# A change to a kernel

A Trainium2 kernel in raw Bass. Each change is traced through the code before it is run; then its result is given, and at the end why.

## The inputs

From the reference program:

~~~python
kernel_name = 'mk_prb_d1_jaxref_r2_8697a6'
~~~

The reference program's inputs, by name, type and shape:

~~~text
L0_attn_x: float32 [4, 1024, 1024]
L0_attn_Wq: float32 [1024, 1024]
L0_attn_bq: float32 [1024]
L0_attn_Wk: float32 [1024, 1024]
L0_attn_bk: float32 [1024]
L0_attn_Wv: float32 [1024, 1024]
L0_attn_bv: float32 [1024]
L0_attn_Wg: float32 [1024, 1024]
L0_attn_bg: float32 [1024]
L0_attn_Wo: float32 [1024, 1024]
L0_attn_bo: float32 [1024]
L0_attn_gn_w: float32 [1024]
L0_attn_gn_b: float32 [1024]
L0_attn_decay: float32 [16]
L0_ffn_weight: float32 [1024, 1024]
L0_ffn_bias: float32 [1024]
L0_ffn_x_tensor_scale: float32 []
~~~

## The kernel

This version passes the check below. Parts that the changes do not touch are left out, as marked.

~~~python
from contextlib import ExitStack
import numpy as np
import concourse.bass as bass
from concourse import mybir
F32 = mybir.dt.float32
F16 = mybir.dt.float16
BF16 = mybir.dt.bfloat16
I32 = mybir.dt.int32
# ... lines 9 to 15 stand in the diff
HEADS = 16
HD = E // HEADS
PAIRS = HEADS // 2
KT = E // P
HK = KT // 2
GROUP = 512
CH = GROUP // P
GROUPS = BATCH * SEQ // GROUP
VW = HD + 1
SUB = 64
# ... lines 26 to 33 left out
MATS = ("k", "v", "q", "g")
SLICES = 2 * len(MATS)
BATCHES = PAIRS // 2 + 1
# ... lines 37 to 41 left out
START, FIRST, SECOND, MIDDLE, TAIL = range(5)
BODIES = (0, CH, CH, CH * (GROUPS - 2), CH)
PER = {
# ... lines 45 to 50 left out
    "attn_full": (1, 2, 2, 2, 0), "gstats": (0, 2, 2, 2, 0), "within": (0, 2, 2, 2, 0), "normed": (1, 2, 2, 2, 0),
    "gated": (1, 2, 2, 2, 0), "y_ready": (1, 2, 2, 2, 0),
    "xn_ready": (4, 1, 1, 1, 0), "xq_ready": (1, 1, 1, 1, 0),
    "xhi_ready": (8, 1, 1, 1, 0), "xlo_ready": (1, 1, 1, 1, 0), "xT_full": (8, 0, 0, 0, 0), "xnT_ready": (8, 0, 0, 0, 0),
    "f_max": (1, 2, 0, 0, 0),
    "res_biased": (0, 0, 1, 1, 1), "out_ready": (0, 0, 1, 1, 1), "late_full": (0, 0, 0, 0, 2), "late_added": (0, 0, 0, 0, 2), "late_ready": (1, 0, 0, 0, 1),
    "xqf_ready": (0, 0, 2, 0, 0), "xqf_moved": (1, 0, 2, 0, 0), "f_loaded": (0, 2, 2, 0, 0),
    "xq_moved": (1, 1, 1, 1, 0), "x_moved": (1, 2, 2, 2, 0),
# ... lines 59 to 65 stand in the diff
PRIMED_ACT = ("mm0_free", "mm1_free", "t0_free", "t1_free", "normed")
PRIMED_DVE = ("probs_ready", "xq_ready", "f_max", "late_ready")
PRIMED_POOL = ("gated", "y_ready", "xlo_ready")
PRIMED_SP = ("out_stored", "late_stored", "xq_moved", "xqf_moved", "x_moved")
PRIMED = PRIMED_PE + PRIMED_ACT + PRIMED_DVE + PRIMED_POOL + PRIMED_SP
def at(name, phase, body, k):
    unit = 16 if name in DMA else 1
    if phase == START:
        return ((name in PRIMED) + k) * unit
    base = PER[name][START] + sum(PER[name][f] * BODIES[f] for f in range(FIRST, phase))
    return body * (PER[name][phase] * unit) + (base + k) * unit
# ... lines 77 to 82 left out
def run_phase(eng, phase, body):
# ... lines 84 to 90 left out
    else:
        group = {SECOND: 1, TAIL: GROUPS}[phase]
        with eng.Fori(0, BODIES[phase]) as i:
            body(phase, i, group % 2, i, group)
def build(nc, a):
    with ExitStack() as ctx:
        def sb(name, shape, dt=F32):
            return ctx.enter_context(nc.sbuf_tensor(name, shape, dt))
        def bank(name):
            return ctx.enter_context(nc.psum_tensor(name, [P, GROUP], F32))
        xnT = sb("xnT", [P, 2, 2, KT, GROUP], F16)
        yT = sb("yT", [P, 2, 2, PAIRS, GROUP], F16)
        wo = sb("wo", [P, 2, KT, E], F16)
        wf = sb("wf", [P, KT, E], BF16)
        wring = sb("wring", [P, 4, 2, KT, P], F16)
# ... lines 106 to 111 stand in the diff
        lam = sb("lam", [P, PAIRS])
        out_bias = sb("out_bias", [P, E])
        cols = sb("cols", [P, 7])
        maxs = sb("maxs", [P, 53])
        alls = sb("alls", [P, 53])
        found = sb("found", [P, BATCHES, 2, 7])
        back = sb("back", [P, BATCHES, 2, 7])
        up = sb("up", [P, BATCHES, 2, 7])
        down = sb("down", [P, 4, PAIRS])
        kq_down = sb("kq_down", [P, 2])
        o_found = sb("o_found", [P, 3, KT])
        carry = sb("carry", [P, PAIRS, VW])
# ... lines 124 to 128 left out
        gate = sb("gate", [P, 2, GROUP])
# ... lines 130 to 137 left out
        xt = sb("xt", [P, E])
# ... lines 139 to 147 left out
        EXTRA, FMAX = SLICES * BATCHES, SLICES * BATCHES + 5
        col = lambda i: cols[:, i:i + 1]
        extra_max = lambda i: alls[:, EXTRA + i:EXTRA + i + 1]
        x_r6, w_ts, w_r6, ffn_scale, out_scale, y_gain, y_least = (col(i) for i in range(7))
        const = {name: consts[:, first:first + n] for name, (first, n) in CONSTS.items()}
        ident, ages, causal, pos, dec_h, dec_c, left, x_ts = (const[name] for name in (
# ... lines 154 to 157 left out
        mm = [bank("mm0"), bank("mm1")]
        tp = [bank("tp0"), bank("tp1")]
        banks = {"mm0": mm[0], "mm1": mm[1], "t0": tp[0], "t1": tp[1]}
        four = ctx.enter_context(nc.psum_tensor("four", [P, 4, GROUP], F32))
        sc = [four[:, 0], four[:, 1]]
        ao = [four[:, 2], four[:, 3]]
        s = {name: ctx.enter_context(nc.semaphore(name)) for name in PER}
        const_in = ctx.enter_context(nc.semaphore("const_in"))
        bias_in = ctx.enter_context(nc.semaphore("bias_in"))
        raw_in = [ctx.enter_context(nc.semaphore(f"raw_in{c}")) for c in range(SLICES)]
        stored = [ctx.enter_context(nc.semaphore(f"stored{c}")) for c in range(SLICES)]
        bounded = ctx.enter_context(nc.semaphore("bounded"))
        summed = ctx.enter_context(nc.semaphore("summed"))
# ... lines 171 to 177 stand in the diff
        lo_done = ctx.enter_context(nc.semaphore("lo_done"))
        masked = ctx.enter_context(nc.semaphore("masked"))
        ages_scaled = ctx.enter_context(nc.semaphore("ages_scaled"))
        tables = ctx.enter_context(nc.semaphore("tables"))
        x_in = [ctx.enter_context(nc.semaphore(f"x_in{j}")) for j in range(CH)]
        bias_sum = ctx.enter_context(nc.semaphore("bias_sum"))
        pe_turn = ctx.enter_context(nc.semaphore("pe_turn"))
        v_ones = ctx.enter_context(nc.semaphore("v_ones"))
        raw = wf[:].rearrange("p a b -> p (a b)").bitcast(F32), yT[:, 1].rearrange("p a b c -> p (a b c)").bitcast(F32)
        raw = [raw[c // 4][:, c % 4 * E:(c % 4 + 1) * E] for c in range(SLICES)]
        def halves(b, c):
# ... lines 189 to 194 stand in the diff
        late_res = probs[:].rearrange("p a b c -> p (a b c)")
        def increment(bk, k):
            c = k // 2
            if k % 2 == 0:
                return tp[bk][:, c * VW:(c + 1) * VW]
            first = CH * SUB + c % 2 * VW
            return sc[c // 2][:, first:first + VW]
        block = ctx.enter_context(nc.Block())
        def waiter(eng, phase, body):
            return lambda name, k: eng.wait_ge(s[name], at(name, phase, body, k))
        @block.sync
        def _(sp):
            for name in PRIMED_SP:
                sp.sem_inc(s[name], 16)
            def load_raw(b, c):
                if b:
                    sp.wait_ge(lo_done, SLICES * (b - 1) + c + 1)
                src = a["w_o"][c * P:(c + 1) * P, :] if b == BATCHES - 1 else a["w_" + MATS[c % 4]][2 * b + c // 4]
                sp.dma_start(raw[c], src).then_inc(raw_in[c], 16)
            def store_parts(b, c):
                sp.wait_ge(lo_done, SLICES * b + c + 1)
                for r in (0, PAIRS) if b == 0 and c < 4 else (2 * b + c // 4,):
                    sp.dma_start(a["parts"][c % 4, r].rearrange("p (b x) -> p b x", b=2), halves(b, c))\
                      .then_inc(stored[c], 16)
# ... lines 219 to 228 left out
            def body(phase, i, parity, q, group):
                w = waiter(sp, phase, i)
                rows = ds(group * GROUP - GROUP + q * P, P) if phase != FIRST else None
                def load_x(ahead):
                    first = group * GROUP + GROUP + q * P + ahead * P
                    sp.dma_start(xt[:], a["x"][ds(first, P), :]).then_inc(s["x_loaded"], 16)
                def load_f(j):
                    sp.dma_start(ftile[:], a["w_f"][ds(q * (2 * P) + j * P, P), :]).then_inc(s["f_loaded"], 16)
                def load_f_raw(t):
                    if t:
                        sp.wait_ge(s["f_max"], at("f_max", START, 0, t))
# ... lines 240 to 245 left out
                def move_x():
                    sp.dma_start(xqT[:, 1 - parity, ds(q, 1)].rearrange("p a k t -> p (a k) t"), xq[:],
                                 transpose=True).then_inc(s["xq_moved"], 16)
# ... lines 249 to 252 left out
                def load_slice(u, n):
                    w(f"mm{n % 2}_full", mm_use(u, n))
                    if (phase, i, u) == (FIRST, 0, 0):
                        sp.wait_ge(stored[n], 32)
                        sp.wait_ge(lo_done, 4 + n + 1)
                        src, dst = wo[:, :, 4 + n, :], wring[:, n].rearrange("p b k x -> p b (k x)")
                    else:
                        if phase == FIRST:
                            wait_stored(n, q * 2 + u + 1)
                        src = a["parts"][n, ds(q * 2 + u + 1, 1)].rearrange("a p n -> p (a n)")
                        dst = wring[:, n].rearrange("p a b c -> p (a b c)")
                    sp.dma_start(dst, src).then_inc(s["w_" + MATS[n]], 16)
                if phase == TAIL:
# ... lines 266 to 269 left out
                    sp.wait_ge(s["x_loaded"], at("x_loaded", TAIL, 0, 0))
                    sp.dma_start(xt[:], a["out"][ds(q * P, P), :]).then_inc(s["x_loaded"], 16)
                    w("late_ready", 1)
                    sp.dma_start(a["out"][ds(q * P, P), :], xt[:]).then_inc(s["late_stored"], 16)
# ... lines 274 to 276 left out
                if phase == FIRST:
# ... lines 278 to 282 left out
                    def pass_on(slices):
                        for c in slices:
                            if i + 1 < BATCHES - 1:
                                store_parts(i + 1, c)
# ... lines 287 to 308 stand in the diff
                    pass_on(range(4, SLICES))
                    load_slice(1, 2)
                    next_f()
                    load_slice(1, 3)
# ... lines 313 to 315 left out
                if phase == SECOND:
                    w("f_max", 0)
                    load_f(0)
                    load_slice(0, 0)
                    load_slice(0, 1)
                    move_x_parts()
                    load_slice(0, 2)
# ... lines 323 to 336 left out
                for n in range(4):
                    load_slice(0, n)
# ... lines 339 to 341 left out
                for n in range(4):
                    load_slice(1, n)
                w("out_ready", 1)
                sp.dma_start(a["out"][rows, :], res[:]).then_inc(s["out_stored"], 16)
                move_x()
# ... lines 347 to 354 stand in the diff
                sp.wait_ge(s[name], at(name, TAIL, CH, 0))
            sp.wait_ge(s["x_loaded"], at("x_loaded", TAIL, CH, 0))
        @block.gpsimd
        def _(pool):
# ... lines 359 to 361 left out
            nc.gpsimd.tensor_tensor(dmask[:], ages.unsqueeze(1).broadcast_to([P, HEADS, SUB]),
                                    dec_h.unsqueeze(2).broadcast_to([P, HEADS, SUB]), ALU.mult)
# ... lines 364 to 371 stand in the diff
            pool.wait_ge(bias_in, 16 * 2)
            nc.gpsimd.tensor_tensor(out_bias[:], out_bias[:], res[:], ALU.add).then_inc(bias_sum, 1)
            def body(phase, i, parity, q, group):
# ... lines 375 to 379 left out
                def decay_q(u):
                    w("kq_split", 2 * u + 2)
                    factor = qfac[:, ds(q * 2 + u, 1), :].broadcast_to([P, CH, P])
# ... lines 383 to 385 left out
                def gate_y(u):
# ... lines 387 to 389 left out
                    hi, lo = (yT[:, parity, j, ds(q * 2 + u, 1), :].rearrange("p a t -> p (a t)") for j in range(2))
                    nc.gpsimd.tensor_tensor(hi, gn[:], gate[:, u], ALU.mult)
                    nc.gpsimd.tensor_tensor(gate[:, u], gn[:], gate[:, u], ALU.mult).then_inc(s["gated"], 1)
                    w("gated", u + 1)
                    nc.gpsimd.tensor_tensor(lo, gate[:, u], hi, ALU.subtract).then_inc(s["y_ready"], 1)
                def x_lo():
                    w("xhi_ready", 1)
                    nc.gpsimd.tensor_tensor(xhl[:, 1], xt[:], xhl[:, 0], ALU.subtract).then_inc(s["xlo_ready"], 1)
# ... lines 398 to 405 left out
                    return
                split(1, kT[:], kparts)
# ... lines 408 to 417 stand in the diff
                split(4, qT[:, 1], qparts)
                decay_q(1)
                gate_y(0)
                if phase == SECOND:
                    add_biases()
                gate_y(1)
            for phase in (FIRST, SECOND, MIDDLE, TAIL):
                run_phase(pool, phase, body)
        @block.scalar
        def _(act):
# ... lines 428 to 440 left out
            def square(b, slices):
                for c in slices:
                    act.wait_ge(raw_in[c], 16 * (b + 1))
                    if b:
                        act.wait_ge(stored[c], 16 * (b if c >= 4 else b + 1))
                    at_slice = SLICES * b + c
                    nc.scalar.activation(halves(b, c)[:, 0].bitcast(BF16), raw[c], ACT.Square,
                                         accum_out=maxs[:, at_slice:at_slice + 1]).then_inc(bounded, 1)
            def scale_of(b, c):
                return o_up[:, c:c + 1] if b == BATCHES - 1 else up[:, b, c // 4, c % 4:c % 4 + 1]
            def split_hi(b, slices):
                act.wait_ge(scales, b + 2 if b else slices[0] // 4 + 1)
                for c in slices:
                    nc.scalar.activation(halves(b, c)[:, 0], raw[c], ACT.Copy, scale=scale_of(b, c)).then_inc(hi_done, 1)
            w = waiter(act, START, 0)
            square(0, range(0, 4))
# ... lines 457 to 459 left out
            split_hi(0, range(0, 4))
            square(0, range(4, SLICES))
            split_hi(0, range(4, SLICES))
            def body(phase, i, parity, q, group):
# ... lines 464 to 467 left out
                def evacuate(u, n):
                    use = mm_use(u, n)
                    w(f"mm{n % 2}_full", use)
                    dst = (kT[:], vT[:], qT[:, u], gate[:, u])[n]
                    if n == 3:
                        w("y_ready", 0)
                    if n == 0 and u == 1:
                        w("scores_full", 1)
                    if n % 2 == 0:
                        nc.scalar.activation((kparts, None, qparts)[n][:, 0], mm[0][:], ACT.Identity,
                                             bias=bias[:, n, pair(u)], scale=down[:, n, pair(u)])
                    nc.scalar.activation(dst, mm[n % 2][:], ACT.Silu if n == 3 else ACT.Identity,
                                         bias=bias[:, n, pair(u)], scale=down[:, n, pair(u)])\
                      .then_inc(s[f"mm{n % 2}_free"], 1)
                def x_hi():
                    w("x_moved", 0)
                    w("xn_ready", 1)
                    nc.scalar.activation(xhl[:, 0], xt[:], ACT.Copy).then_inc(s["xhi_ready"], 1)
                def decay_k(u):
                    bk, use = uses[f"k{u}"]
                    w(f"t{bk}_full", use)
                    for h in range(2):
                        last = nc.scalar.activation(
                            kn[:, :, h, :], tp[bk][:].rearrange("p (c h d) -> p c h d", c=CH, h=2)[:, :, h, :],
                            ACT.Copy, scale=kfac[:, ds(q * 4 + 2 * u + h, 1)])
                    last.then_inc(s[f"t{bk}_free"], 1)
                def copy_v(u):
                    bk, use = uses[f"v{u}"]
                    w(f"t{bk}_full", use)
                    nc.scalar.activation(v1[:, :, :, 0:HD], tp[bk][:].rearrange("p (c h d) -> p c h d", c=CH, h=2),
                                         ACT.Copy).then_inc(s[f"t{bk}_free"], 1)
                def normalize(u):
                    w("gstats", u + 1)
                    for c in range(CH):
                        for h in range(2):
                            g = h * CH + c
                            last = nc.scalar.activation(
                                work[:, c * P + h * HD:c * P + (h + 1) * HD], ao[h][:, c * VW:c * VW + HD],
                                ACT.Identity, bias=gs[:, 1, g:g + 1], scale=gs[:, 4, g:g + 1])
                    last.then_inc(s["normed"], 1)
                def affine(u, back=0):
                    bk, use = bank_uses(phase)[f"g{u}"]
                    w(f"t{bk}_full", use - 5 * back)
                    w("gated", u - 2 * back)
                    at_pair = ds(q * 2 + 1 + u - 2 * back, 1)
                    nc.scalar.activation(gn[:], tp[bk][:],
                                         ACT.Identity, bias=gnp[:, 1, at_pair], scale=gnp[:, 0, at_pair])\
                      .then_inc(s[f"t{bk}_free"], 1)
# ... lines 516 to 552 stand in the diff
            body(TAIL, 0, 0, 0, GROUPS)
        @block.vector
        def _(dve):
            for name in PRIMED_DVE:
                dve.sem_inc(s[name], 1)
            here = {"phase": START, "body": 0, "n": 0, "scale_n": 0}
            def then(ins):
                here["n"] += 1
                if here["phase"] is None:
                    ins.then_inc(s["scale_step"], 1)
                    dve.wait_ge(s["scale_step"], here["n"])
                else:
                    ins.then_inc(s["step"], 1)
                    dve.wait_ge(s["step"], at("step", here["phase"], here["body"], here["n"]))
# ... lines 567 to 576 left out
            def layernorm(x):
                for h in range(2):
                    last = V.bn_stats(ls[:, 6 * h:6 * h + 6], x[:, h * GROUP:(h + 1) * GROUP])
                then(last)
                V.memset(ls[:, 17:18], 0.0)
                then(V.bn_aggr(ls[:, 12:14], ls[:, 0:12]))
                then(V.tensor_scalar(ls[:, 14:15], ls[:, 13:14], EPS, None, ALU.add))
                rsqrt(ls[:, 15:16], ls[:, 14:15], ls[:, 16:17])
                V.tensor_scalar(x, x, ls[:, 12:13], ls[:, 15:16], ALU.subtract, ALU.mult)\
                 .then_inc(s["xn_ready"], 1)
            def quantize_scales(tile, ts, r6):
                amax, t, e, b, r = (qs[:, j, :] for j in range(5))
                then(V.tensor_reduce(amax, tile[:].rearrange("p (n b) -> p n b", b=BLK), AX_X, ALU.max,
                                     apply_absolute_value=True))
                then(V.tensor_scalar(t, amax, r6, F8_MAX, ALU.mult, ALU.min))
                then(V.tensor_scalar(e.bitcast(I32), t.bitcast(I32), EXP_BITS, None, ALU.bitwise_and))
                then(V.tensor_scalar(e, e, 2.0 ** -6, 1.5 * 2.0 ** 20, ALU.max, ALU.mult))
                then(V.tensor_tensor(t, t, e, ALU.add))
                then(V.tensor_tensor(b, t, e, ALU.subtract))
                then(V.scalar_tensor_tensor(r, b, 0.0, b, ALU.is_equal, ALU.add))
                then(V.tensor_scalar(r, r, ts, None, ALU.mult))
                then(V.reciprocal(r, r))
            def half(tile, h):
                return tile[:, h * GROUP:(h + 1) * GROUP]
            def quantize_half(tile, h, out=xq, done="xq_ready"):
# ... lines 602 to 609 left out
                last = V.tensor_tensor(blocks(half(out, h)), blocks(xa[:]), b, ALU.mult)
                if h:
                    last.then_inc(s[done], 1)
                else:
                    then(last)
            def x_lo(t, j):
                w("xhi_ready", 2 * t + j + 1)
                parts = (xnT[:, 0, i, j * HK:(j + 1) * HK, t * P:(t + 1) * P] for i in range(2))
                hi, lo = parts
                V.tensor_tensor(lo, x_banks[2 * t + j][:].rearrange("p (k t) -> p k t", k=HK), hi, ALU.subtract)\
                 .then_inc(s["xnT_ready"], 1)
            def in_scales(work_of):
                saved = dict(here)
                here.update(phase=None, n=saved["scale_n"])
                work_of()
                n = here["n"]
                here.update(saved)
                here["scale_n"] = n
            def roots(z, sums, number):
                dve.wait_ge(summed, number)
# ... lines 630 to 677 left out
            def split_lo(b, slices):
                for c in slices:
                    dve.wait_ge(hi_done, SLICES * b + c + 1)
                    scale = o_up[:, c:c + 1] if b == BATCHES - 1 else up[:, b, c // 4, c % 4:c % 4 + 1]
                    part = halves(b, c)
                    V.scalar_tensor_tensor(part[:, 1], raw[c], scale, part[:, 0], ALU.mult, ALU.subtract)\
                     .then_inc(lo_done, 1)
            stats = gst[:].rearrange("p a b -> p (a b)")
            mv = ls[:, 0:2 * CH].rearrange("p (t x) -> p t x", x=2)
            var, y, t4 = (ls[:, 8 + 4 * j:12 + 4 * j] for j in range(3))
            dve.wait_ge(const_in, 16)
# ... lines 689 to 695 stand in the diff
            then(V.tensor_scalar(x_r6, x_ts, F4_MAX, None, ALU.mult))
            then(V.reciprocal(x_r6, x_r6))
            for t in range(CH):
                dve.wait_ge(x_in[t], 16)
                for h in range(2):
                    last = V.bn_stats(stats[:, 12 * t + 6 * h:12 * t + 6 * h + 6], xs[t][:, h * GROUP:(h + 1) * GROUP])
            then(last)
            V.memset(ls[:, 19:20], 0.0)
# ... lines 704 to 716 stand in the diff
            dve.wait_ge(tables, 1)
            then(V.tensor_scalar(kfac[:], kfac[:], HD ** -0.5, None, ALU.mult))
            for t in range(CH):
                for j in range(2):
                    x_lo(t, j)
                if t == 1:
                    dve.wait_ge(masked, 1)
                    in_scales(lambda: slice_scales(0, slice(0, 1), 1))
            split_lo(0, range(0, 4))
            in_scales(lambda: slice_scales(0, slice(1, 2), 2))
# ... lines 727 to 735 stand in the diff
                then(V.reciprocal(w_r6, w_r6))
            def body(phase, i, parity, q, group):
                w = waiter(dve, phase, i)
                enter(phase, i)
                uses = bank_uses(phase)
                if phase == TAIL:
                    w("x_loaded", 1)
                    w("late_full", 2)
                    for h in range(2):
                        V.scalar_tensor_tensor(half(xt, h), sc[h], ffn_scale, half(xt, h), ALU.mult, ALU.add)\
# ... lines 746 to 755 left out
                def mask_scores(u):
                    w("scores_full", u + 1)
                    w("attn_full", u)
                    for h in range(2):
                        factor = dmask[:, ds(q * 4 + 2 * u + h, 1), :].broadcast_to([P, CH, SUB])
                        last = V.tensor_tensor(probs[:, h, :, 0:SUB],
                                               sc[h][:, 0:CH * SUB].rearrange("p (c t) -> p c t", c=CH), factor,
                                               ALU.mult)
                    last.then_inc(s["probs_ready"], 1)
                def states(u):
# ... lines 766 to 778 left out
                def group_norm(u):
# ... lines 780 to 783 left out
                    for h in range(2):
                        for c in range(CH):
                            g = h * CH + c
                            last = V.bn_stats(gst[:, g, :], ao[h][:, c * VW:c * VW + HD])
# ... lines 788 to 801 left out
                def find_f_max():
                    for f in f_tiles:
                        dve.wait_ge(s["f_loaded"], at("f_loaded", START, 0, f + 1))
                        V.tensor_reduce(maxs[:, FMAX + f:FMAX + f + 1], ftile[:], AX_X, ALU.max,
                                        apply_absolute_value=True).then_inc(s["f_max"], 1)
                        break
                def scale_batch():
                    if i + 1 < BATCHES - 1:
                        in_scales(lambda: slice_scales(i + 1, slice(0, 2), i + 3))
                    else:
                        in_scales(lambda: output_scales(i + 3))
                def f_half(h):
                    quantize_half(ftile, h, xqf, "xqf_ready")
                def f_scales(j):
# ... lines 816 to 821 stand in the diff
                quantize_scales(xt, x_ts, x_r6)
                w("xq_moved", 0)
                quantize_half(xt, 0)
# ... lines 825 to 856 stand in the diff
                if phase == SECOND:
                    emit_half(w, 1, "mm1", 5)
                    emit_done(w, "mm1_free", 5)
                    f_half(1)
                if phase == MIDDLE:
# ... lines 862 to 868 stand in the diff
                assert here["n"] == PER["step"][phase], (phase, here["n"])
            def emit_half(w, h, bank, use):
                o = half(res, h)
                if h == 0:
                    w("res_biased", 1)
                w(f"{bank}_full", use)
                V.scalar_tensor_tensor(o, banks[bank][:], out_scale, o, ALU.mult, ALU.add)\
                 .then_inc(s[f"{bank}_free"], 1)
            def emit_linear(w, h, bank, use, after="mm0", after_use=None):
# ... lines 878 to 881 left out
                 .then_inc(s[f"{bank}_free"], 1)
            def emit_done(w, name, use):
# ... lines 884 to 890 stand in the diff
        def _(pe):
            for name in PRIMED_PE:
                pe.sem_inc(s[name], 1)
            MM = nc.tensor.matmul
            def sum_slices(b, first, count):
                pe.wait_ge(bounded, SLICES * b + first + count)
                at_batch = slice(SLICES * b + first, SLICES * b + first + count)
                MM(slice_sums[:, first:first + count], ones[:], maxs[:, at_batch], start=True, stop=True)\
# ... lines 899 to 904 stand in the diff
                    for k in range(HK):
                        last = nc.tensor.transpose(x_banks[2 * t + j][:, k * P:(k + 1) * P],
                                                   xs[t][:, (j * HK + k) * P:(j * HK + k + 1) * P], ident)
                    last.then_inc(s["xT_full"], 1)
            pe.wait_ge(ones_set, 1)
            pe.wait_ge(s["xnT_ready"], 1)
            sum_slices(0, 0, 4)
            pe.wait_ge(sums_read, 1)
            sum_slices(0, 4, 4)
            def finish_half(w, parity, q, h, bank, use):
# ... lines 915 to 918 left out
                for k in range(KT):
                    for yj, wj in ((0, 0), (0, 1), (1, 0)):
                        last = MM(out[:], y[:, yj, k, ds(q * P, P)],
                                  wo[:, wj, k, h * GROUP:(h + 1) * GROUP], start=(n == 0), stop=(n == 3 * KT - 1))
                        n += 1
                last.then_inc(s[f"{bank}_full"], 1)
            def linear(out, parity, q, h):
                xs = xqT[:, 1 - parity, ds(q, 1)].rearrange("p a k t -> p (a k) t")
                for k in range(KT):
                    last = MM(out, xs[:, k, :], wf[:, k, h * GROUP:(h + 1) * GROUP],
                              start=(k == 0), stop=(k == KT - 1))
                return last
            def finish_linear(w, parity, q, h, bank, use):
                w(f"{bank}_free", use - 1)
                pe.wait_ge(s["xqf_moved"], at("xqf_moved", MIDDLE, 0, 0))
                linear(banks[bank][:], parity, q, h).then_inc(s[f"{bank}_full"], 1)
            def body(phase, i, parity, q, group, last_g=True):
# ... lines 936 to 939 left out
                def transpose_g(u, back=0):
# ... lines 941 to 943 left out
                    for c in range(CH):
                        last = nc.tensor.transpose(tp[bk][:, c * P:(c + 1) * P], work[:, c * P:(c + 1) * P], ident)
                    last.then_inc(s[f"t{bk}_full"], 1)
                if phase == TAIL:
                    pe.wait_ge(s["xq_moved"], i * 16 + at("xq_moved", TAIL, 0, 1 - CH))
# ... lines 949 to 955 left out
                    pe.wait_ge(s["y_ready"], at("y_ready", TAIL, 0, 0))
# ... lines 957 to 959 left out
                def project(u, n):
# ... lines 961 to 967 left out
                    for k in range(KT):
                        for wj, xj in ((0, 0), (0, 1), (1, 0)):
                            last = MM(mm[n % 2][:], wring[:, n, wj, k, :], xnT[:, parity, xj, k, :],
                                      start=(j == 0), stop=(j == 3 * KT - 1))
                            j += 1
                    last.then_inc(s[f"mm{n % 2}_full"], 1)
                def transpose_kv(u, which, src, evacuated):
# ... lines 975 to 977 left out
                    for c in range(CH):
                        last = nc.tensor.transpose(tp[bk][:, c * P:(c + 1) * P], src[:, c * P:(c + 1) * P], ident)
                    last.then_inc(s[f"t{bk}_full"], 1)
                def scores(u):
                    w("kq_split", 2 * u + 2)
                    w("probs_ready", u)
                    pe.sem_inc(pe_turn, 1)
                    for c in range(CH):
                        for kj, qj in ((0, 0), (0, 1), (1, 0)):
                            for par in range(2):
                                for h in range(2):
                                    r, out = slice(h * HD, (h + 1) * HD), slice(par * SUB, (par + 1) * SUB)
                                    at_t = slice(c * P + par * SUB, c * P + (par + 1) * SUB)
                                    last = MM(sc[h][out, c * SUB:(c + 1) * SUB], kparts[r, kj, at_t],
                                              qparts[r, qj, at_t], start=(kj + qj == 0), stop=(kj == 1))
                    last.then_inc(s["scores_full"], 1)
                def state_increments(u):
# ... lines 995 to 1001 left out
                    for k in range(SUBS):
                        rows, c = slice(k % 2 * SUB, (k % 2 + 1) * SUB), k // 2
                        for h in range(2):
                            last = MM(increment(bk, k)[h * HD:(h + 1) * HD], kn[rows, c, h, :], v1[rows, c, h, :],
                                      start=True, stop=True)
                    last.then_inc(s[f"t{bk}_full"], 1)
                tokens = lambda k: slice(k % 2 * SUB, (k % 2 + 1) * SUB)
                columns = lambda k: slice(k // 2 * VW, (k // 2 + 1) * VW)
                def attend_within(u):
                    w("normed", u)
                    pe.sem_inc(pe_turn, 1)
                    for k in range(SUBS):
                        for h in range(2):
                            last = MM(ao[h][tokens(k), columns(k)], probs[tokens(k), h, k // 2, 0:SUB],
                                      v1[tokens(k), k // 2, h, :], start=(k < 2), stop=False, skip_group_check=True)
                    last.then_inc(s["within"], 1)
                def attend_earlier(u):
# ... lines 1019 to 1023 left out
                    for k in range(1 if parity == 0 else 0, SUBS):
                        for h in range(2):
                            r = slice(h * HD, (h + 1) * HD)
                            last = MM(ao[h][tokens(k), columns(k)], qT[r, u, k * SUB:(k + 1) * SUB], state[r, k],
                                      start=False, stop=True, skip_group_check=True)
                    last.then_inc(s["attn_full"], 1)
                pe.wait_ge(s["xnT_ready"], 2 * CH)
# ... lines 1031 to 1051 stand in the diff
                attend_within(0)
                transpose_kv(1, "k", kT, 0)
                project(1, 2)
                attend_earlier(0)
                transpose_kv(1, "v", vT, 1)
                project(1, 3)
                scores(1)
                if phase == FIRST:
# ... lines 1060 to 1078 left out
            pe.wait_ge(lo_done, SLICES * BATCHES)
# ... lines 1080 to 1083 left out
def kernel(**inputs):
# ... lines 1085 to 1124 left out
    a["parts"] = nc.dram_tensor("parts", (4, PAIRS + 1, P, 2 * KT * P), F16, kind="Internal").ap()
# ... lines 1126 to 1129 left out
~~~

## The check

Each version is built for the chip and then run in the instruction-level simulator with its race detector on. The run must end, and the outputs must be finite and agree with the reference within bounds. A version can fail by a data race, a semaphore race, a deadlock, NaN or inf, wrong values, a read of memory that it has not written, or a refusal by the build. The simulator fills memory that was never written with NaN and refuses most reads of bytes that still belong to an earlier tile. The race detector takes semaphore waits and drains, with what follows from them, as order. Queue order serves between TensorE's matmuls and transposes, except in the row-tile case below; on another engine it does not order a compute instruction's write after an earlier compute instruction's read, whatever the distance. It also counts as data races, when nothing orders them, two engines on one PSUM bank and 32-partition quadrant, reads included; two matmuls from different row tiles of one tiling mode into one bank and quadrant; and two Pool instructions in which different Q7 cores both read or both write the same 16 partitions, the cores being counted from each operand's start partition. A wait on an engine's compute instruction covers its earlier compute instructions. Most reads of SBUF or PSUM bytes last written under another tensor's name are refused, padding included.

## Change 1, to the kernel above

~~~diff
--- before.py
+++ after.py
@@ -9,7 +9,6 @@
 ALU = mybir.AluOpType
 ACT = mybir.ActivationFunctionType
 AX_X = mybir.AxisListType.X
-RMAX = bass.bass_isa.ReduceOp.max
 ds = bass.ds
 P = 128
 BATCH, SEQ, E = 4, 1024, 1024
@@ -59,7 +58,7 @@
     "x_loaded": (1, 1, 1, 1, 1), "res_loaded": (0, 0, 1, 1, 1),
     "out_stored": (1, 0, 1, 1, 1), "late_stored": (1, 0, 0, 0, 1),
     "w_k": (0, 2, 2, 2, 0), "w_v": (0, 2, 2, 2, 0), "w_q": (0, 2, 2, 2, 0), "w_g": (0, 2, 2, 2, 0),
-    "step": (21, 82, 128, 84, 0),
+    "step": (23, 82, 128, 84, 0),
 }
 DMA = {"xq_moved", "xqf_moved", "f_loaded", "x_moved", "x_loaded", "res_loaded", "out_stored", "late_stored", "w_k", "w_v", "w_q", "w_g"}
 PRIMED_PE = ("mm0_full", "mm1_full", "attn_full")
@@ -106,6 +105,7 @@
         xqT = sb("xqT", [P, 2, CH, KT, P], BF16)
         consts = sb("consts", [P, NCONST])
         ones = sb("ones", [P, P])
+        f_row = sb("f_row", [P, P])
         dmask = sb("dmask", [P, HEADS, SUB])
         qfac = sb("qfac", [P, PAIRS, P])
         kfac = sb("kfac", [P, HEADS])
@@ -171,7 +171,9 @@
         sums_read = ctx.enter_context(nc.semaphore("sums_read"))
         ones_set = ctx.enter_context(nc.semaphore("ones_set"))
         row_max = ctx.enter_context(nc.semaphore("row_max"))
-        all_max = ctx.enter_context(nc.semaphore("all_max"))
+        row_turned = ctx.enter_context(nc.semaphore("row_turned"))
+        f_spread = ctx.enter_context(nc.semaphore("f_spread"))
+        f_turned = ctx.enter_context(nc.semaphore("f_turned"))
         scales = ctx.enter_context(nc.semaphore("scales"))
         s["scale_step"] = ctx.enter_context(nc.semaphore("scale_step"))
         hi_done = ctx.enter_context(nc.semaphore("hi_done"))
@@ -189,6 +191,10 @@
             if b == 0 and c < 4:
                 return wring[:, c].rearrange("p b k x -> p b (k x)")
             return wo[:, :, c, :]
+        NEXTRA = FMAX - EXTRA
+        spread = gate[:].rearrange("p a b -> p (a b)")[:, 0:NEXTRA * P]
+        turned = four[:, 0:2].rearrange("p b x -> p (b x)")[:, 0:NEXTRA * P]
+        f_max_turned = ao[0][:, CH * VW:CH * VW + P]
         slice_sums = ao[0][:, GROUP - SLICES:GROUP]
         xs = [xt[:], probs[:].rearrange("p a b c -> p (a b c)"), ftile[:], qT[:].rearrange("p a b -> p (a b)")]
         x_banks = [four[:, 2], four[:, 3], four[:, 0], four[:, 1], tp[0], tp[1], mm[0], mm[1]]
@@ -287,22 +293,26 @@
                             if i + 2 < BATCHES:
                                 load_raw(i + 2, c)
                     for n in range(2):
+                        if i == 0:
+                            load_raw(1, 4 + n)
                         load_slice(0, n)
-                        if i == 0:
-                            store_parts(0, 4 + n)
-                            load_raw(1, 4 + n)
+                    if i == 0:
+                        load_raw(1, 6)
+                        load_raw(1, 7)
                     next_f()
                     load_slice(0, 2)
+                    if i == 0:
+                        for c in range(4, SLICES):
+                            store_parts(0, c)
                     move_x_parts()
+                    load_slice(0, 3)
+                    if i > 0:
+                        pass_on(range(0, 4))
                     w("xq_ready", 1)
                     move_x()
                     load_x(1)
-                    load_slice(0, 3)
                     if i == 0:
-                        for n in (2, 3):
-                            store_parts(0, 4 + n)
-                            load_raw(1, 4 + n)
-                    pass_on(range(0, 4))
+                        pass_on(range(0, 4))
                     load_slice(1, 0)
                     load_slice(1, 1)
                     next_f()
@@ -347,8 +357,8 @@
             sp.wait_ge(s["xT_full"], at("xT_full", START, 0, 2))
             sp.dma_start(xt[:], a["x"][GROUP:GROUP + P, :]).then_inc(s["x_loaded"], 16)
             for c in range(4):
+                load_raw(1, c)
                 store_parts(0, c)
-                load_raw(1, c)
             for phase in (FIRST, SECOND, MIDDLE, TAIL):
                 run_phase(sp, phase, body)
             for name in ("out_stored", "late_stored", "w_k", "w_v", "w_q", "w_g"):
@@ -364,8 +374,6 @@
             nc.gpsimd.tensor_tensor(qfac[:], pos.unsqueeze(1).broadcast_to([P, PAIRS, P]),
                                     dec_c.unsqueeze(2).broadcast_to([P, PAIRS, P]), ALU.mult)\
               .then_inc(ages_scaled, 1)
-            pool.wait_ge(row_max, 1)
-            nc.gpsimd.partition_all_reduce(alls[:, EXTRA:FMAX], maxs[:, EXTRA:FMAX], P, RMAX).then_inc(all_max, 1)
             pool.wait_ge(tables, 1)
             nc.gpsimd.tensor_tensor(dmask[:], dmask[:], causal.unsqueeze(1).broadcast_to([P, HEADS, SUB]),
                                     ALU.mult).then_inc(masked, 1)
@@ -408,10 +416,6 @@
                 split(2, qT[:, 0], qparts)
                 decay_q(0)
                 x_lo()
-                if phase == FIRST and i == CH - 1:
-                    pool.wait_ge(s["f_max"], at("f_max", SECOND, 0, 0))
-                    nc.gpsimd.partition_all_reduce(alls[:, FMAX:FMAX + KT], maxs[:, FMAX:FMAX + KT],
-                                                   P, RMAX).then_inc(all_max, 1)
                 split(3, kT[:], kparts)
                 if phase == MIDDLE:
                     add_biases()
@@ -516,37 +520,65 @@
                 if phase == TAIL:
                     affine(1, 1)
                     return
-                first = phase == FIRST and i == 0
-                later = phase == FIRST and i > 0
-                if later:
-                    square(i + 1, range(0, 4))
+                if phase == FIRST:
+                    first_group(evacuate, affine, x_hi, copy_v, decay_k, normalize, i)
+                    return
                 evacuate(0, 0)
                 evacuate(0, 1)
-                if not first:
-                    affine(1, 1)
+                affine(1, 1)
                 x_hi()
-                if later:
-                    square(i + 1, range(4, SLICES))
                 evacuate(0, 2)
                 copy_v(0)
                 decay_k(0)
-                if later:
-                    split_hi(i + 1, range(0, 4))
                 evacuate(0, 3)
-                if first:
-                    square(1, range(0, SLICES))
                 evacuate(1, 0)
                 evacuate(1, 1)
                 decay_k(1)
-                if first:
-                    split_hi(1, range(0, 4))
-                if phase == FIRST:
-                    split_hi(i + 1, range(4, SLICES))
                 evacuate(1, 2)
                 copy_v(1)
                 normalize(0)
                 evacuate(1, 3)
                 affine(0)
+                normalize(1)
+            def first_group(evacuate, affine, x_hi, copy_v, decay_k, normalize, i):
+                hi = lambda *slices: split_hi(i + 1, slices)
+                if i == 1:
+                    square(2, range(0, SLICES))
+                evacuate(0, 0)
+                evacuate(0, 1)
+                if i:
+                    affine(1, 1)
+                x_hi()
+                if i:
+                    hi(0, 1)
+                evacuate(0, 2)
+                copy_v(0)
+                decay_k(0)
+                if i:
+                    hi(2, 3)
+                else:
+                    square(1, range(0, 4))
+                evacuate(0, 3)
+                if i:
+                    hi(4, 5, 6, 7)
+                else:
+                    square(1, range(4, SLICES))
+                evacuate(1, 0)
+                evacuate(1, 1)
+                decay_k(1)
+                if i == 0:
+                    hi(0, 1, 2, 3)
+                evacuate(1, 2)
+                copy_v(1)
+                if i == 0:
+                    hi(4, 5, 6, 7)
+                elif i + 2 < BATCHES:
+                    square(i + 2, range(0, 4))
+                normalize(0)
+                evacuate(1, 3)
+                affine(0)
+                if 0 < i < BATCHES - 2:
+                    square(i + 2, range(4, SLICES))
                 normalize(1)
             for phase in (FIRST, SECOND, MIDDLE):
                 run_phase(act, phase, body)
@@ -689,7 +721,9 @@
             for j, src in enumerate((gnp[:, 0, :], gnp[:, 1, :], bias[:, 3, :], bias[:, 0, :], bias[:, 2, :])):
                 last = V.tensor_reduce(maxs[:, EXTRA + j:EXTRA + j + 1], src, AX_X, ALU.max,
                                        apply_absolute_value=True)
-            last.then_inc(row_max, 1)
+            then(last)
+            V.tensor_copy(spread.rearrange("p (j x) -> p j x", x=P),
+                          maxs[:, EXTRA:FMAX].unsqueeze(2).broadcast_to([P, NEXTRA, P])).then_inc(row_max, 1)
             V.memset(ones[:], 1.0).then_inc(ones_set, 1)
             V.memset(state[:], 0.0)
             then(V.memset(v1[:], 1.0))
@@ -704,13 +738,14 @@
             for t in range(CH):
                 last = V.bn_aggr(mv[:, t, :], stats[:, 12 * t:12 * t + 12])
             then(last)
+            dve.wait_ge(row_turned, 1)
+            then(V.tensor_reduce(alls[:, EXTRA:FMAX], turned.rearrange("p (j x) -> p j x", x=P), AX_X, ALU.max))
             then(V.tensor_scalar(var, mv[:, :, 1:2].rearrange("p t x -> p (t x)"), EPS, None, ALU.add))
             rsqrt(y, var, t4)
             for t in range(CH):
                 V.tensor_scalar(xs[t], xs[t], mv[:, t, 0:1], y[:, t:t + 1], ALU.subtract, ALU.mult)\
                  .then_inc(s["xn_ready"], 1)
             w = waiter(dve, START, 0)
-            dve.wait_ge(all_max, 1)
             then(V.tensor_scalar(y_gain, extra_max(0), HD ** 0.5, extra_max(1), ALU.mult, ALU.add))
             then(V.tensor_scalar(y_least, extra_max(2), 1.0, y_gain, ALU.add, ALU.mult))
             then(V.tensor_scalar(y_gain, y_gain, E ** 0.5, None, ALU.mult))
@@ -727,9 +762,12 @@
             split_lo(0, range(4, SLICES))
             dve.wait_ge(bias_sum, 1)
             assert here["n"] == PER["step"][START], ("start", here["n"])
+            def spread_f_max():
+                in_scales(lambda: then(V.tensor_reduce(w_ts, maxs[:, FMAX:FMAX + KT], AX_X, ALU.max)))
+                V.tensor_copy(f_row[:], w_ts.broadcast_to([P, P])).then_inc(f_spread, 1)
             def weight_scales():
-                dve.wait_ge(all_max, 2)
-                then(V.tensor_reduce(w_ts, alls[:, FMAX:FMAX + KT], AX_X, ALU.max))
+                dve.wait_ge(f_turned, 1)
+                then(V.tensor_reduce(w_ts, f_max_turned, AX_X, ALU.max))
                 then(V.tensor_scalar(w_ts, w_ts, 1.0 / (F8_MAX * F4_MAX), None, ALU.mult))
                 then(V.tensor_scalar(w_r6, w_ts, F4_MAX, None, ALU.mult))
                 then(V.tensor_tensor(ffn_scale, w_ts, x_ts, ALU.mult))
@@ -816,6 +854,42 @@
                     w("f_loaded", j + 1)
                     quantize_scales(ftile, w_ts, w_r6)
                     w("xqf_moved", j)
+                if phase == FIRST:
+                    if i == CH - 1:
+                        spread_f_max()
+                    w("x_loaded", 0)
+                    layernorm(xt[:])
+                    w("xn_ready", 1)
+                    quantize_scales(xt, x_ts, x_r6)
+                    w("xq_moved", 0)
+                    quantize_half(xt, 0)
+                    if i == CH - 1:
+                        in_scales(weight_scales)
+                    if i:
+                        scale_batch()
+                        split_lo(i + 1, range(0, 6))
+                    mask_scores(0)
+                    if i == 0:
+                        scale_batch()
+                    quantize_half(xt, 1)
+                    if i:
+                        split_lo(i + 1, range(6, SLICES))
+                    states(0)
+                    find_f_max()
+                    if i == 0:
+                        split_lo(1, range(0, 4))
+                    group_norm(0)
+                    find_f_max()
+                    if i == 0:
+                        split_lo(1, range(4, 6))
+                    mask_scores(1)
+                    states(1)
+                    if i == 0:
+                        split_lo(1, range(6, SLICES))
+                    group_norm(1)
+                    find_f_max()
+                    assert here["n"] == PER["step"][phase], (phase, here["n"])
+                    return
                 w("x_loaded", 0)
                 layernorm(xt[:])
                 w("xn_ready", 1)
@@ -825,32 +899,20 @@
                 quantize_half(xt, 1)
                 if phase == SECOND:
                     f_scales(0)
-                if phase == FIRST and i:
-                    scale_batch()
-                    split_lo(i + 1, range(0, 4))
                 mask_scores(0)
                 if phase == SECOND:
                     f_half(0)
-                find_f_max()
-                if phase == FIRST and i:
-                    split_lo(i + 1, range(4, 6))
-                if phase == FIRST and i == 0:
-                    scale_batch()
                 states(0)
                 if phase == SECOND:
                     f_half(1)
-                if phase == FIRST:
-                    split_lo(i + 1, range(6 if i else 0, SLICES))
                 group_norm(0)
-                find_f_max()
                 if phase == SECOND:
                     f_scales(1)
                 mask_scores(1)
                 if phase == SECOND:
                     f_half(0)
                 states(1)
-                if phase != FIRST:
-                    emit_half(w, 0, "mm0", 5)
+                emit_half(w, 0, "mm0", 5)
                 if phase == MIDDLE:
                     emit_linear(w, 0, "mm1", 5)
                 group_norm(1)
@@ -862,7 +924,6 @@
                     emit_half(w, 1, "t1", 4)
                     emit_linear(w, 1, "mm1", 6, "t1", 4)
                     emit_done(w, "mm1_free", 6)
-                find_f_max()
                 if phase == MIDDLE and parity == 0:
                     for _ in range(2):
                         then(V.tensor_copy(ls[:, 17:18], ls[:, 15:16]))
@@ -884,7 +945,6 @@
                 w(name, use)
                 V.tensor_copy(ls[:, 19:20], ls[:, 15:16]).then_inc(s["out_ready"], 1)
             run_phase(dve, FIRST, body)
-            in_scales(weight_scales)
             for phase in (SECOND, MIDDLE, TAIL):
                 run_phase(dve, phase, body)
         @block.tensor
@@ -899,6 +959,10 @@
                     .then_inc(summed, 1)
             pe.wait_ge(const_in, 16)
             w = waiter(pe, START, 0)
+            pe.wait_ge(row_max, 1)
+            for j in range(NEXTRA):
+                last = nc.tensor.transpose(turned[:, j * P:(j + 1) * P], spread[:, j * P:(j + 1) * P], ident)
+            last.then_inc(row_turned, 1)
             for t in range(CH):
                 w("xn_ready", t + 1)
                 for j in range(2):
@@ -1031,21 +1095,24 @@
                 pe.wait_ge(s["x_moved"], group * (CH * 2 * 16) + 16)
                 project(0, 0)
                 project(0, 1)
+                if phase == FIRST and i:
+                    w("normed", 0)
+                    if i == CH - 1:
+                        pe.wait_ge(f_spread, 1)
+                        nc.tensor.transpose(f_max_turned, f_row[:], ident).then_inc(f_turned, 1)
+                    sum_slices(i + 1, 0, SLICES)
                 if last_g:
                     transpose_g(1, 1)
                 project(0, 2)
                 transpose_kv(0, "v", vT, 1)
                 transpose_kv(0, "k", kT, 0)
-                if phase == FIRST and i:
-                    w("normed", 0)
-                    sum_slices(i + 1, 0, SLICES)
                 project(0, 3)
                 project(1, 0)
-                scores(0)
-                project(1, 1)
                 if phase == FIRST and i == 0:
                     pe.wait_ge(sums_read, 2)
                     sum_slices(1, 0, SLICES)
+                scores(0)
+                project(1, 1)
                 state_increments(0)
                 if phase == FIRST:
                     pe.wait_ge(sums_read, i + 3)
~~~

### Trace

1. Hunks in order.
- RMAX goes. START `step` goes from 21 to 23. `f_row` [P,128] F32 is added.
- `all_max` goes; `row_turned`, `f_spread`, `f_turned` come.
- Views are added: `spread` on `gate`, `turned` on banks `sc[0]`/`sc[1]`, `f_max_turned` on `ao[0]` columns 260:388.
- SP FIRST: `load_raw`, `load_slice`, `store_parts`, `pass_on` are reordered, and in START `load_raw(1, c)` comes before the store.
- Pool: both `partition_all_reduce` calls are gone.
- ACT: FIRST becomes `first_group`, with squares and hi splits moved.
- DVE: the spread copy, the reduce of `turned`, `spread_f_max`, `weight_scales` inside body 3, and a FIRST body of its own.
- PE: START transposes into `turned`, an `f_row` transpose, and `sum_slices` moved.

2. START step count. `then(last)` and `then(V.tensor_reduce(alls[:, EXTRA:FMAX] ...))` add two, so 21 + 2 = 23. The assert holds.

3. New START operands. EXTRA = 8*5 = 40, FMAX = 45, NEXTRA = 5. `spread` is 640 of the 1024 floats of `gate`. `turned` takes columns 0:512 of `four[:,0]` and 0:128 of `four[:,1]`; each transpose lies in one bank. `maxs` is covered by `then(last)`, and `row_max` rides on the copy. PE waits for const_in and row_max before the transposes, and DVE waits for row_turned before the reduce. Does an x transpose overwrite `turned` during that reduce? x_banks[2] is `four[:,0]`, first written after `w("xn_ready", 2)`. DVE raises xn_ready only after the reduce, which `then` waits for. ACT's first `gate` write is in `evacuate(0, 3)`, behind PE's later mm1_full. These close, and PE's row_turned needs nothing from xn_ready, so there is no cycle.

4. START SP swap: `load_raw(1, c)` and `store_parts(0, c)` both wait for lo_done c + 1. One writes `raw[c]`, the other reads wring slot c. The bytes are disjoint.

5. SP body 0, new order: load_raw(1,4), load_slice(0,0), load_raw(1,5), load_slice(0,1), load_raw(1,6), load_raw(1,7), next_f, load_slice(0,2), store_parts(0,4..7), move_x_parts, load_slice(0,3). The raw loads wait for lo_done 5..8, which START's split_lo gives.

6. Which bytes does load_slice read in body 0? `(phase, i, u) == (FIRST, 0, 0)` gives `src = wo[:, :, 4 + n, :]`; for n = 3 that is wo slot 7. Completion raises w_g by 16, and the waits ahead of the issue are mm1_full for use (0,3), stored[3] >= 32 and lo_done >= 8.

7. Who next writes wo slot 7? `halves(1, 7)` returns `wo[:, :, 7, :]`, since b is not 0. ACT in body 0 runs `evacuate(0, 3)` and then `square(1, range(4, SLICES))`. At c = 7 it waits for raw_in[7] >= 32 and, as `16 * (b if c >= 4 else b + 1)`, stored[7] >= 16. It then writes `halves(1, 7)[:, 0].bitcast(BF16)`, which is wo[:, 0, 7, :].

8. Does stored[7] cover the load_slice read? Before the change, load_slice(0,3) was issued ahead of store_parts(0,7). Now store_parts(0,7) is issued ahead of load_slice(0,3). Its completion can therefore precede even the issue of that load. raw_in[7] comes from load_raw(1,7), also issued earlier.

9. Can another wait cover it? evacuate(0,3) waits for mm1_full, the very count that releases load_slice(0,3), so both are released together. The next consumer of w_g for this load is project(1,3), issued after project(1,2), and on ACT its mm1_full is awaited only in `evacuate(1, 3)`, after the square. Evacuations (0,0)..(0,3) precede that load's completion. A 16-bit DMA read of slot 7 half 0 and an ACT write of the same bytes are left unordered. On the chip the square could put garbage in the g weights of pair 1. This is a write after read with no wait.

10. Slots 4 to 6: load_slice(0,0..2) are still issued ahead of store_parts(0,4..6). The Trainium skill says DMAs of one queue do not complete in FIFO order, though each engine's semaphore write is strongly ordered behind its earlier writes. This order is at least retained there; it is lost for slot 7.

11. Second place, body 3 (i == CH - 1). PE: after `w("normed", 0)` and f_spread it transposes `f_row` into ao[0] columns 260:388 and raises f_turned, then runs `sum_slices(4, 0, SLICES)` into `slice_sums`, ao[0] columns 504:512. Its printed wait is bounded >= 40. ACT finishes those squares in body 2: `square(4, 0..3)` before normalize(0) and `square(4, 4..7)` before normalize(1).

12. DVE's `weight_scales` waits for f_turned >= 1 and reads `f_max_turned` in the same bank, all four quadrants. Does anything hold the sum matmul back until that read ends, or make the read wait for summed? The matmul waits on nothing from the read. `roots` waits for summed only in scale_batch, after weight_scales. DVE's other printed waits in between (x_loaded, xn_ready, xq_moved with k = 0) concern DVE itself or DMAs of earlier bodies. So TensorE writes and VectorE reads bank ao[0] unordered. The skill's PSUM page treats this pair on one bank and quadrant as a collision, whatever the columns.

13. Are the f maxima complete at spread_f_max in body 3? The lines of `f_tiles` are left out. Three find_f_max calls per body fit 3 + 3 + 2 = 8 by body 2; this cannot be settled from the page.

14. Deadlock, body 0: PE now does sum_slices(1) before scores(0), needing bounded 16. ACT squares 4..7 wait for stored[4..7], issued by SP after load_slice(0,2), which needs project(0,2). Squares 0..3 follow decay_k(0), which needs transpose_kv(0). PE issues all those earlier, so no cycle. sums_read 2 comes from START's scale step. DVE scale_batch follows mask_scores(0), which needs scores(0), which needs the sums but not scale_batch. ACT's `hi(0..3)` needs scales 3, delivered after mask_scores(0). That needs kq_split 2 through Pool, fed by evacuations (0,0) and (0,2), already done. It closes.

15. Weighing. Two orders are missing: wo slot 7, DMA read against ACT square in body 0, met first; and bank ao[0], PE sum against DVE reduce in body 3. Either is a conflict by missing order alone, whatever the timing. No earlier hang, bad operand or count mismatch was found. The forecast is a data race reported by the detector.

Verdict before the run: it fails with a data race (chance of passing: 5 in 100).

### Result

The version failed with a data race.

~~~text
RaceCondition: Single-core race (core 0)
WRITE(wo) without proper synchronization with prior op READ(wo) that updates w_g to 16, but this WRITE only waited on w_g >= 0. The prior op is SDMA packets on HWDGE queue of SP (qSPDynamicHW) engines 0,1,2,3,4,5,6,7,8,9,10,11,12,13,14,15 (#42 on engine 0).
Prior Instruction I-129 :  SP DMACopy wait:S[lo_done]>=8 out=[dt.float16@wring_set+6144:[[8192, 128], [1024, 2], [1, 1024]]] in=[dt.float16@wo_set+7168:[[16384, 128], [8192, 2], [1, 1024]]] queue=qSPDynamicHW mode=Copy oob_is_err=True cce_op=AluOpType.bypass single_packet=False ant_dge_precooked=False  update:S[w_g]+=16
Current Instruction I-2367 : ACT Activation wait:S[stored7]>=16 out=[dt.bfloat16@wo_set+7168:[[16384, 128], [1, 1024]], dt.float32@maxs_set+15:[[53, 128], [1, 1]]] in=[dt.float32@yT_set+7168:[[8192, 128], [1, 1024]], 0, 1, 0] func=ActivationFunctionType.Square  update:S[bounded]++1
~~~

## Trying a fix

Steps 8 and 9 found it: I-129 is `load_slice(0, 3)` reading `wo_set+7168`, I-2367 the ACT square behind `stored7`>=16. `store_parts(0, 7)` must again follow that load. Step 12's bank `ao[0]` conflict needs the sum matmul ahead of `f_turned`.

~~~diff
--- before.py
+++ after.py
@@ -302,9 +302,9 @@
                     next_f()
                     load_slice(0, 2)
+                    move_x_parts()
+                    load_slice(0, 3)
                     if i == 0:
                         for c in range(4, SLICES):
                             store_parts(0, c)
-                    move_x_parts()
-                    load_slice(0, 3)
                     if i > 0:
                         pass_on(range(0, 4))
@@ -1098,8 +1098,8 @@
                 if phase == FIRST and i:
                     w("normed", 0)
+                    sum_slices(i + 1, 0, SLICES)
                     if i == CH - 1:
                         pe.wait_ge(f_spread, 1)
                         nc.tensor.transpose(f_max_turned, f_row[:], ident).then_inc(f_turned, 1)
-                    sum_slices(i + 1, 0, SLICES)
                 if last_g:
                     transpose_g(1, 1)
~~~

Each `stored` increment now follows the slot's load read on the same rings. The sum precedes `f_turned`, and both DVE reads of `ao[0]` follow that count; columns are disjoint, so the transpose keeps the sums. New waits close: `load_slice(0, 3)` needs `project(0, 3)`, which PE issues before the sums, and ACT squares 4 to 7 only after `evacuate(0, 3)`. The left-out waits of `move_x_parts` and other moved accesses remain the risk. Chance of passing: 77 in 100.

The patched version passed the check.

The run confirms that the patched version passes; it was not run on a chip. The patch cures the `wo` fault. It also puts `store_parts(0, 4)` to `store_parts(0, 6)` behind `move_x_parts` and `load_slice(0, 3)`, though their loads were already issued ahead; moving the store of slot 7 alone would do. That gives up part of the new SP order. The "must" of the try is too strong: `load_raw(1, 7)` issued behind `load_slice(0, 3)` would serve as well, since the square also waits for `raw_in[7]`. Its "needs" is too strong too: a wait of the sum matmul for DVE's read of `f_max_turned` would also order the `ao[0]` pair. The `ao[0]` hunk follows from the code, but no run tested it alone.

## Why change 1 failed

The Trainium skill's DMA page decides it: within one queue of one DMA engine, when a later descriptor completes, an earlier one has finished reading. So the `stored` count of a store issued after the load from the same slot also covers that load's read on their shared rings. Before the change both `store_parts(0, 7)` and `load_raw(1, 7)` were issued after `load_slice(0, 3)`, and the square waits for the counts of both, so either covered the read. The change issues both ahead of that load; ACT had no wait on the load itself.

A chip is exposed too: squares can overwrite weights still being read. Actual corruption: not run.

The trace in hindsight. The forecast was right. Steps 6 to 9 decided it and named the reported pair.

One sentence of step 9 claims too much: "Evacuations (0,0)..(0,3) precede that load's completion". `evacuate(0, 3)` and the load are released by the same count, and nothing orders the one before the other's completion. The missing order that the step concludes from this stands.

Step 12's second fault was not reached by the failing run.

Step 13 rests on the left-out `f_tiles` and SP lines, which the failing result does not settle. That run does not settle step 14's absence of deadlock beyond the point where it stopped either; the patched version ran to the end, with its own order of stores.

To carry over. When DMA issues on one queue are reordered, list each later writer that relied on another DMA's semaphore to cover a read of its bytes, and check that the read is still issued ahead of that DMA on the same rings, or that another wait of the writer covers it. When new PSUM results share a bank, check that each access is ordered, before or after, against every access of another engine to that bank and quadrant.
